# A change to a kernel

A Trainium2 kernel in Tile for eight cores. Each change is traced through the code before it is run; then its result is given, and at the end why.

## The inputs

From the reference program:

~~~python
kernel_name = 'mk_sandwich_d1_jaxref_r8_27681c'
~~~

The reference program's inputs, by name, type and shape, before any split over the cores:

~~~text
L0_attn_x: bfloat16 [16, 256, 256]
L0_attn_wq_codes: bfloat16 [256, 2048]
L0_attn_wq_scales: bfloat16 [8, 2048]
L0_attn_bq: bfloat16 [2048]
L0_attn_wk_codes: bfloat16 [256, 2048]
L0_attn_wk_scales: bfloat16 [8, 2048]
L0_attn_bk: bfloat16 [2048]
L0_attn_wv_codes: bfloat16 [256, 2048]
L0_attn_wv_scales: bfloat16 [8, 2048]
L0_attn_bv: bfloat16 [2048]
L0_attn_wo_codes: bfloat16 [2048, 256]
L0_attn_wo_scales: bfloat16 [64, 256]
L0_attn_bo: bfloat16 [256]
L0_ffn_gate_weight: bfloat16 [64, 256]
L0_ffn_Wg: bfloat16 [64, 176, 256]
L0_ffn_Wu: bfloat16 [64, 176, 256]
L0_ffn_Wd: bfloat16 [64, 256, 176]
L0_ffn_Sg: bfloat16 [352, 256]
L0_ffn_Su: bfloat16 [352, 256]
L0_ffn_Sd: bfloat16 [256, 352]
~~~

## The kernel

This version passes the check below.

~~~python
import math
import concourse.bass as bass
from concourse import mybir
from concourse.libnrt import PhysicalAddress
from concourse.masks import make_identity
from concourse.replica_groups import get_dma_mask_from_physical, logical_to_physical_core_id
FP = mybir.dt.float32
BF = mybir.dt.bfloat16
U32 = mybir.dt.uint32
I32 = mybir.dt.int32
I16 = mybir.dt.int16
ALU = mybir.AluOpType
ACT = mybir.ActivationFunctionType
AX = mybir.AxisListType
PSUM = bass.MemoryType.PSUM
DRAM = bass.MemoryType.DRAM
RG = [list(range(8))]
NH = 16
def route_to_rank0(tc, cc, sem, dst, src):
    for arm in tc.SwitchCoreId([mybir.EngineType.Pool]):
        rank = arm.logical % 8
        base = arm.logical - rank
        phys = [logical_to_physical_core_id(base + r, arm.node_id_4) for r in range(8)]
        masks = [get_dma_mask_from_physical(phys[r], phys[0]) for r in range(1, 8)]
        if rank:
            to = PhysicalAddress.from_phys(phys[0])
            cc.remote_dma(dst[:, rank - 1], src, remote_sem=sem, pid=to.pnc, routing_id=to.rid, dma_engine_mask=masks[rank - 1])
        else:
            cc.wait_inc(sem, sum(bin(m).count("1") for m in masks), acquire=[dst])
EPS = 1e-5
def input_shard_spec():
    a = ("core_a", "core_b", "hbm")
    return {
        "L0_ffn_Wg": (a, None, None),
        "L0_ffn_Wu": (a, None, None),
        "L0_ffn_Wd": (a, None, None),
    }
def kernel(tc, ins, outs):
    nc = tc.nc
    out = outs[0]
    pid = nc.partition_id()
    V, S, G, T = nc.vector, nc.scalar, nc.gpsimd, nc.tensor
    dma = nc.sync.dma_start
    x = ins["L0_attn_x"]
    SCALE = 1.0 / math.sqrt(128.0)
    with (
        tc.sbuf_pool(name="per", bufs=1) as per,
        tc.tile_pool(name="wk", bufs=2) as wk,
        tc.tile_pool(name="dr", bufs=1, space=DRAM) as dr,
    ):
        raw_cm = tc.tile_pool(name="raw", bufs=1, side="right")
        raw = raw_cm.__enter__()
        pa_cm = tc.tile_pool(name="pa", bufs=1)
        pa = pa_cm.__enter__()
        ps_cm = tc.tile_pool(name="ps", bufs=2, space=PSUM)
        ps = ps_cm.__enter__()
        def psg(shape, dt=FP, name="g"):
            return ps.tile(shape, dt, tag="g", bufs=3, name=name)
        def pss(shape, dt=FP, name="s"):
            return ps.tile(shape, dt, tag="s", bufs=2, name=name)
        xt = per.tile([128, 4, 256], BF, name="xt")
        for i2 in range(2):
            dma(
                out=xt[:, 2 * i2 : 2 * i2 + 2, :],
                in_=x[bass.ds(pid + 8 * i2, 1)].rearrange("b (t p) d -> p (b t) d", p=128),
            )
        wqkv = {n: [] for n in "qkv"}
        scq = {n: [] for n in "qkv"}
        braw = per.tile([48, 128], BF, name="braw")
        for hg in range(4):
            cs = slice(hg * 512, hg * 512 + 512)
            for n in "qkv":
                w = pa.tile([128, 2, 512], BF, name=f"w{n}{hg}")
                sc = pa.tile([128, 512], BF, tag="sc", bufs=12, name="sc")
                q = nc.scalar.dma_start if hg == 0 and n != "v" else dma
                q(out=w[:], in_=ins[f"L0_attn_w{n}_codes"].rearrange("(p k) f -> p k f", k=2)[:, :, cs])
                sv = ins[f"L0_attn_w{n}_scales"][:, cs]
                (nc.scalar.dma_start if hg == 0 and n == "q" else dma)(out=sc[:], in_=sv.unsqueeze(1).to_broadcast([8, 16, 512]))
                wqkv[n].append(w)
                scq[n].append(sc)
            if hg == 0:
                for i, n in enumerate("qkv"):
                    dma(out=braw[16 * i : 16 * i + 16], in_=ins[f"L0_attn_b{n}"].rearrange("(h d) -> h d", d=128))
        wo = per.tile([128, 16, 256], BF, name="wo")
        dma(out=wo[:], in_=ins["L0_attn_wo_codes"].rearrange("(k p) f -> p k f", p=128))
        sv = ins["L0_attn_wo_scales"].rearrange("(k b) f -> b k f", b=4)
        wosc = pa.tile([128, 16, 256], BF, name="wosc")
        for b in range(4):
            dma(out=wosc[32 * b : 32 * b + 32], in_=sv[b : b + 1].to_broadcast([32, 16, 256]))
        bo = per.tile([1, 256], BF, name="bo")
        dma(out=bo[:], in_=ins["L0_attn_bo"].rearrange("(o f) -> o f", o=1))
        gwr = per.tile([64, 256], BF, name="gwr")
        dma(out=gwr[:], in_=ins["L0_ffn_gate_weight"][:, :])
        sgr = raw.tile([88, 4, 256], BF, name="sgr")
        sur = raw.tile([88, 4, 256], BF, name="sur")
        sdr = raw.tile([128, 2, 352], BF, name="sdr")
        dma(out=sgr[:], in_=ins["L0_ffn_Sg"].rearrange("(k p) f -> p k f", p=88))
        dma(out=sur[:], in_=ins["L0_ffn_Su"].rearrange("(k p) f -> p k f", p=88))
        dma(out=sdr[:], in_=ins["L0_ffn_Sd"].rearrange("(k p) f -> p k f", p=128))
        wgr = raw.tile([88, 16, 256], BF, name="wgr")
        wur = raw.tile([88, 16, 256], BF, name="wur")
        wdr = raw.tile([128, 16, 176], BF, name="wdr")
        dma(out=wgr[:], in_=ins["L0_ffn_Wg"].rearrange("e (k p) f -> p (e k) f", p=88))
        dma(out=wur[:], in_=ins["L0_ffn_Wu"].rearrange("e (k p) f -> p (e k) f", p=88))
        dma(out=wdr[:], in_=ins["L0_ffn_Wd"].rearrange("e (k p) f -> p (e k) f", p=128))
        def rstd_of(mv, n, name):
            r = wk.tile([128, n], FP, tag="rstd", name=name)
            V.tensor_scalar(r[:], mv[:, :, 1], EPS, None, ALU.add)
            G.tensor_tensor(r[:], r[:], mhalf[:, 0:n], ALU.pow)
            return r
        def normed(dst, src, mv, r):
            nm = wk.tile([128, 1], FP, tag="nm", name="nm")
            V.scalar_tensor_tensor(nm[:], mv[:, 1, 0:1], -1.0, r[:, 1:2], ALU.mult, ALU.mult)
            S.activation(dst[:, 1, :], src[:, 1, :], ACT.Identity, bias=nm[:], scale=r[:, 1:2])
            V.tensor_scalar(dst[:, 0, :], src[:, 0, :], mv[:, 0, 0:1], r[:, 0:1], ALU.subtract, ALU.mult)
        def stats(mv, i, src):
            st = wk.tile([128, 6], FP, tag="bst", bufs=4, name="bst")
            V.bn_stats(st[:], src)
            V.bn_aggr(mv[:, i, :], st[:])
        def deq(n, hg, eng):
            w = wqkv[n][hg]
            eng.tensor_tensor(w[:], w[:], scq[n][hg][:].unsqueeze(1).to_broadcast([128, 2, 512]), ALU.mult)
        ms = tc.manual_schedule()
        ms.__enter__()
        mhalf = per.tile([128, 4], FP, name="mhalf")
        G.memset(mhalf[:], -0.5)
        ident = per.tile([128, 128], BF, name="ident")
        make_identity(nc, ident[:])
        xn = per.tile([128, 4, 256], BF, name="xn")
        xT = per.tile([128, 2, 512], BF, name="xT")
        mvx = []
        for b in range(2):
            mv0 = wk.tile([128, 2, 2], FP, tag="mv", name="mv0")
            for tt in range(2):
                stats(mv0, tt, xt[:, 2 * b + tt, :])
            mvx.append((mv0, rstd_of(mv0, 2, "r0")))
        deq("q", 0, V)
        for b in range(2):
            mv0, r0 = mvx[b]
            pt = psg([128, 2, 256], BF, name="xTp")
            for tt in range(2):
                t = 2 * b + tt
                V.tensor_scalar(xn[:, t, :], xt[:, t, :], mv0[:, tt, 0:1], r0[:, tt : tt + 1], ALU.subtract, ALU.mult)
                for k in range(2):
                    T.transpose(pt[:, k, tt * 128 : tt * 128 + 128], xn[:, t, :].rearrange("p (c k) -> p k c", k=2)[:, k, :], ident[:])
            S.copy(xT[:, :, b * 256 : b * 256 + 256], pt[:])
            if b == 0:
                deq("k", 0, V)
                bqk = per.tile([128, 48], FP, name="bqk")
                bt = psg([128, 48], BF, name="bTp")
                T.transpose(bt[:], braw[:], ident[0:48, 0:48])
                V.tensor_copy(bqk[:], bt[:])
                deq("v", 0, V)
        bvT = per.tile([128, 16], BF, name="bvT")
        V.tensor_copy(bvT[:], bqk[:, 32:48])
        for hg in range(1, 4):
            deq("v", hg, G)
        identf = ones = tri = onesE = pcol_i = pcol = colE = colJ = row_i = row = selE = sel = HM = colH = selX = hi_pos = row0 = ioH = ioL = jq = gtab = gown = cf = coef = allx = yd = zz = A2 = None
        def const_side():
            nonlocal identf, ones, tri, onesE, pcol_i, pcol, colE, colJ, row_i, row, selE, sel, HM, colH, selX, hi_pos, row0, ioH, ioL, jq, gtab, gown, cf, coef, allx, yd, zz, A2
            identf = per.tile([128, 128], FP, name="identf")
            make_identity(nc, identf[:])
            ones = per.tile([128, 128], BF, name="ones")
            G.memset(ones[:], 1.0)
            yield
            tri = per.tile([128, 128], BF, name="tri")
            G.affine_select(out=tri[:], in_=ones[:], pattern=[[1, 128]], compare_op=ALU.is_ge, fill=0.0, base=0, channel_multiplier=-1)
            onesE = per.tile([128, 63], BF, name="onesE")
            G.memset(onesE[:], 0.0)
            yield
            G.memset(onesE[:, 31:32], 1.0)
            pcol_i = per.tile([128, 1], I32, name="pcol_i")
            G.iota(pcol_i[:], pattern=[[0, 1]], base=0, channel_multiplier=1)
            pcol = per.tile([128, 1], FP, name="pcol")
            yield
            G.tensor_copy(pcol[:], pcol_i[:])
            def fiota(name, shape, pattern, base=0, dt=FP, rr=None, **kw):
                t = per.tile(shape, dt, name=name)
                G.iota(t[:] if rr is None else t[:].rearrange(rr, **kw), pattern=pattern, base=base, channel_multiplier=0, allow_small_or_imprecise_dtypes=True)
                return t
            colE = fiota("colE", [128, 128], [[0, 16], [1, 8]], rr="p (q e) -> p q e", e=8)
            colJ = fiota("colJ", [128, 128], [[1, 16], [0, 8]], rr="p (q e) -> p q e", e=8)
            row_i = per.tile([128, 2], I32, name="row_i")
            yield
            V.tensor_scalar(row_i[:, 0:1], pcol_i[:], 7, None, ALU.bitwise_and)
            V.tensor_scalar(row_i[:, 1:2], pcol_i[:], 3, None, ALU.logical_shift_right)
            row = per.tile([128, 2], FP, name="row")
            G.tensor_copy(row[:], row_i[:])
            yield
            selE = per.tile([128, 128], BF, name="selE")
            V.tensor_scalar(selE[:], colE[:], row[:, 0:1], None, ALU.is_equal)
            sel = per.tile([128, 128], BF, name="sel")
            V.scalar_tensor_tensor(sel[:], colJ[:], row[:, 1:2], selE[:], ALU.is_gt, ALU.mult)
            yield
            HM = per.tile([96, 12, 8], BF, name="HM")
            colH = fiota("colH", [96, 96], [[1, 12], [0, 8]], rr="p (q e) -> p q e", e=8)
            V.tensor_scalar(HM[:].rearrange("p a b -> p (a b)"), colH[:], row[0:96, 1:2], None, ALU.is_equal)
            yield
            selX = per.tile([96, 8, 8], BF, name="selX")
            V.tensor_copy(selX[:], selE[0:96, 0:8].unsqueeze(1).to_broadcast([96, 8, 8]))
            hi_pos = per.tile([96, 1], FP, name="hi_pos")
            V.tensor_scalar(hi_pos[:], row[0:96, 1:2], 0.5, None, ALU.is_gt)
            yield
            V.tensor_scalar(selX[:, 0, :], selX[:, 0, :], hi_pos[:], None, ALU.mult)
            row0 = per.tile([96, 1], FP, name="row0")
            V.tensor_scalar(row0[:], pcol[0:96], 0.5, None, ALU.is_lt)
            ioH = fiota("ioH", [128, 96], [[1, 12], [0, 8]], dt=I16, rr="p (q e) -> p q e", e=8)
            yield
            ioL = fiota("ioL", [128, 64], [[1, 8], [0, 8]], dt=I16, rr="p (q e) -> p q e", e=8)
            jq = [fiota(f"jq{hb}", [128, 16, 64], [[128, 16], [0, 64]], base=128 + 2048 * hb, dt=BF) for hb in range(2)]
            gtab = fiota("gtab", [32, 8, 4], [[2, 8], [16, 2], [1, 2]], rr="p r (a b) -> p r a b", b=2)
            gown = per.tile([32, 4], FP, name="gown")
            V.tensor_copy(gown[:].rearrange("p (o f) -> p o f", o=1), gtab[:, bass.ds(pid, 1), :])
            yield
            cf = per.tile([32, 4], BF, name="cf")
            V.tensor_scalar(cf[:], gown[:], pcol[0:32], None, ALU.is_gt)
            coef = per.tile([32, 4, 128], BF, name="coef")
            G.tensor_copy(coef[:], cf[:].unsqueeze(2).to_broadcast([32, 4, 128]))
            yield
            allx = dr.tile([4224, 320], BF, name="allx")
            yd = [dr.tile([4224, 256], BF, name=f"yd{c}") for c in range(2)]
            zz = per.tile([128, 320], BF, name="zz")
            G.memset(zz[:], 0.0)
            yield
            dma(out=allx[0:128, :], in_=zz[:])
            [dma(out=y[:].rearrange("(a p) f -> p a f", p=128), in_=zz[:, 0:256].unsqueeze(1).to_broadcast([128, 33, 256])) for y in yd]
            A2 = per.tile([8, 96], FP, name="A2")
            G.memset(A2[:], 0.0)
            yield
        oT = per.tile([128, NH, 512], BF, name="oT")
        qk_t = {}
        v_t = {}
        on_t = {}
        vvs = [pa.tile([128, 2, 4, 132], BF, name=f"vv{i}") for i in range(3)]
        for vv in vvs:
            V.memset(vv[:, :, :, 128:129], 1.0)
        def qk_head(b, hg, j):
            if j == 0:
                qk_t[b, hg] = pa.tile([128, 2, 4, 256], BF, tag="qk", bufs=3, name="qk")
            h = hg * 4 + j
            p = psg([128, 2, 256])
            for i, n in enumerate("qk"):
                for k in range(2):
                    T.matmul(p[:, i, :], wqkv[n][hg][:, k, j * 128 : j * 128 + 128], xT[:, k, b * 256 : b * 256 + 256], start=(k == 0), stop=(k == 1))
            for i in range(2):
                if i == 1 and j % 2 == 1:
                    V.tensor_scalar(qk_t[b, hg][:, i, j, :], p[:, i, :], bqk[:, 16 * i + h : 16 * i + h + 1], None, ALU.add)
                else:
                    S.activation(qk_t[b, hg][:, i, j, :], p[:, i, :], ACT.Identity, bias=bqk[:, 16 * i + h : 16 * i + h + 1])
        def v_tile(b, hg, tt):
            if tt == 0:
                v_t[b, hg] = vvs[(b * 4 + hg) % 3]
            t = 2 * b + tt
            p = psg([128, 512])
            for k in range(2):
                T.matmul(p[:], xT[:, k, t * 128 : t * 128 + 128], wqkv["v"][hg][:, k, :], start=(k == 0), stop=(k == 1))
            V.tensor_copy(v_t[b, hg][:, tt, :, 0:128], p[:].rearrange("p (h d) -> p h d", d=128))
        def qkv(b, hg):
            return [lambda j=j: qk_head(b, hg, j) for j in range(4)] + [lambda tt=tt: v_tile(b, hg, tt) for tt in range(2)]
        def scores(b, hg, jp):
            pT = pa.tile([128, 2, 2, 256], BF, tag="pT", bufs=3, name="pT")
            qk = qk_t[b, hg]
            for jj in range(2):
                sp = pss([128, 2, 256], name="sp")
                for kt in range(2):
                    T.matmul(sp[:, kt, :], qk[:, 1, jp * 2 + jj, kt * 128 : kt * 128 + 128], qk[:, 0, jp * 2 + jj, :], start=True, stop=True)
                S.activation(pT[:, jj], sp[:], ACT.Exp, scale=SCALE)
            return pT
        def av(b, hg, jp, pT, qt):
            vt = v_t[b, hg]
            if jp == 0 and qt == 0:
                on_t[b, hg] = wk.tile([128, 2, 4, 128], BF, tag="on", bufs=2, name="on")
            on = on_t[b, hg]
            op = ps.tile([128, 2, 129], FP, tag="o", bufs=2, name="op")
            for jj in range(2):
                for kt in range(2):
                    T.matmul(op[:, jj, :], pT[:, jj, kt, qt * 128 : qt * 128 + 128], vt[:, kt, jp * 2 + jj, 0:129], start=(kt == 0), stop=(kt == 1))
            rec = wk.tile([128, 2, 1], FP, tag="rec", bufs=4, name="rec")
            V.reciprocal(rec[:], op[:, :, 128:129])
            V.tensor_tensor(on[:, qt, jp * 2 : jp * 2 + 2, :], op[:, :, 0:128], rec[:].to_broadcast([128, 2, 128]), ALU.mult)
        def otr(b, hg):
            on = on_t[b, hg]
            for qt in range(2):
                tp = psg([128, 4, 128], BF, name="oTp")
                for j in range(4):
                    T.transpose(tp[:, j, :], on[:, qt, j, :], ident[:])
                c0 = b * 256 + qt * 128
                (S.copy if qt == 0 else V.tensor_copy)(oT[:, hg * 4 : hg * 4 + 4, c0 : c0 + 128], tp[:])
        zrow = per.tile([1, 512], BF, name="zrow")
        V.memset(zrow[:], 0.0)
        bo2 = per.tile([1, 2, 2, 256], BF, name="bo2")
        def out_bias():
            pb_ = psg([1, 256], name="bvo")
            for h in range(NH):
                T.matmul(pb_[:], bvT[:, h : h + 1], wo[:, h, :], start=(h == 0), stop=(h == NH - 1))
            bf = wk.tile([1, 2, 256], FP, tag="bf", bufs=1, name="bf")
            V.tensor_tensor(bf[:, 0, :], pb_[:], bo[:], ALU.add)
            V.tensor_copy(bo2[:, 0, 0, :], bf[:, 0, :])
            V.tensor_tensor(bf[:, 1, :], bf[:, 0, :], bo2[:, 0, 0, :], ALU.subtract)
            V.tensor_copy(bo2[:, 1, 0, :], bf[:, 1, :])
            V.tensor_copy(bo2[:, :, 1, :], bo2[:, :, 0, :])
        ap_t = {}
        def oproj(b, h0, h1):
            if h0 == 0:
                ap_t[b] = ps.tile([128, 2, 256], FP, tag="ap", bufs=1, name="ap")
                T.matmul(ap_t[b][:].rearrange("p a f -> p (a f)"), ones[0:1, :], zrow[:], start=True, stop=False)
            for h in range(h0, h1):
                for tt in range(2):
                    t = 2 * b + tt
                    T.matmul(ap_t[b][:, tt, :], oT[:, h, t * 128 : t * 128 + 128], wo[:, h, :], start=False, stop=False)
            if h1 == NH:
                for i in range(2):
                    T.matmul(ap_t[b][:].rearrange("p a f -> p (a f)"), ones[0:1, :], bo2[:, i].rearrange("p a f -> p (a f)"), start=False, stop=(i == 1))
        x1 = per.tile([128, 4, 256], FP, name="x1")
        xw = per.tile([128, 4, 320], BF, name="xw")
        xbT = per.tile([128, 2, 512], BF, name="xbT")
        mask = per.tile([128, 4, 64], BF, name="mask")
        wts = per.tile([128, 4, 64], FP, name="wts")
        gT = per.tile([128, 2, 64], FP, name="gT")
        mall = [per.tile([128, 8, 128], BF, name=f"mall{b}") for b in range(2)]
        def gate_weights():
            gst = wk.tile([64, 6], FP, tag="gst", name="gst")
            V.bn_stats(gst[:], gwr[:])
            gmv = wk.tile([64, 2], FP, tag="gmv", name="gmv")
            V.bn_aggr(gmv[:], gst[:])
            gwc = wk.tile([64, 256], FP, tag="gwc", bufs=1, name="gwc")
            V.tensor_scalar(gwc[:], gwr[:], gmv[:, 0:1], None, ALU.subtract)
            yield
            pt = psg([128, 2, 64], FP, name="gTp")
            for k in range(2):
                T.transpose(pt[:, k, :], gwc[:, k * 128 : k * 128 + 128], identf[0:64, 0:64])
            S.copy(gT[:], pt[:])
        def post(b):
            t0 = 2 * b
            ts = slice(t0, t0 + 2)
            p = ap_t[b]
            mv = wk.tile([128, 2, 2], FP, tag="mv", name="mv")
            for tt in range(2):
                stats(mv, tt, p[:, tt, :])
            r = rstd_of(mv, 2, "ra")
            yield
            normed(x1[:, ts, :], p, mv, r)
            for tt in range(2):
                V.tensor_add(x1[:, t0 + tt, :], x1[:, t0 + tt, :], xt[:, t0 + tt, :])
            yield
            xfT = wk.tile([128, 2, 256], FP, tag="xfT", bufs=1, name="xfT")
            pt = psg([128, 2, 256], FP, name="x1Tp")
            for k in range(2):
                for tt in range(2):
                    T.transpose(pt[:, k, tt * 128 : tt * 128 + 128], x1[:, t0 + tt, k * 128 : k * 128 + 128], identf[:])
            S.copy(xfT[:], pt[:])
            yield
            mv2 = wk.tile([128, 2, 2], FP, tag="mv2", name="mv2")
            for tt in range(2):
                stats(mv2, tt, x1[:, t0 + tt, :])
            r2 = rstd_of(mv2, 2, "rb")
            yield
            lg = psg([128, 2, 64], name="lg")
            for tt in range(2):
                for k in range(2):
                    T.matmul(lg[:, tt, :], xfT[:, k, tt * 128 : tt * 128 + 128], gT[:, k, :], start=(k == 0), stop=(k == 1))
            nmx = wk.tile([128, 2], FP, tag="nmx", name="nmx")
            V.tensor_reduce(nmx[:], lg[:], AX.X, ALU.max, negate=True)
            V.tensor_tensor(nmx[:], nmx[:], r2[:], ALU.mult)
            yield
            ex = wk.tile([128, 2, 64], FP, tag="ex", name="ex")
            sm = wk.tile([128, 2], FP, tag="sm", name="sm")
            for tt in range(2):
                S.activation(ex[:, tt, :], lg[:, tt, :], ACT.Exp, bias=nmx[:, tt : tt + 1], scale=r2[:, tt : tt + 1], accum_out=sm[:, tt : tt + 1])
            yield
            gm = wk.tile([128, 2, 8], FP, tag="gm", name="gm")
            V.tensor_reduce(gm[:], ex[:].rearrange("p t (g e) -> p t g e", e=8), AX.X, ALU.max)
            gs = wk.tile([128, 2, 8], FP, tag="gs", name="gs")
            gk = wk.tile([128, 2, 8], FP, tag="gk", name="gk")
            for tt in range(2):
                V.max(gs[:, tt, :], gm[:, tt, :])
            V.tensor_tensor(gk[:], gm[:], gs[:, :, 2:3].to_broadcast([128, 2, 8]), ALU.is_ge)
            em = wk.tile([128, 2, 64], FP, tag="em", name="em")
            V.tensor_tensor(
                em[:].rearrange("p t (g e) -> p t g e", e=8), ex[:].rearrange("p t (g e) -> p t g e", e=8),
                gk[:].unsqueeze(3).to_broadcast([128, 2, 8, 8]), ALU.mult,
            )
            es = wk.tile([128, 2, 8], FP, tag="es", name="es")
            for tt in range(2):
                V.max(es[:, tt, :], em[:, tt, :])
            V.tensor_tensor(mask[:, ts, :], em[:], es[:, :, 5:6].to_broadcast([128, 2, 64]), ALU.is_ge)
            with tc.collective(replica_groups=RG, shared_outs=[mall[b][:]], sems=1) as cc:
                (rsem,) = cc.sems
                inc = cc.remote_dma_broadcast_einops(mall[b][:], mask[:, ts, :].rearrange("p t e -> p (t e)"), remote_sem=rsem, repeat="R p f -> S p R f")
                cc.wait_inc(rsem, inc, acquire=[mall[b][:]])
            rs = wk.tile([128, 2], FP, tag="rs", name="rs")
            V.reciprocal(rs[:], sm[:])
            V.tensor_tensor(wts[:, ts, :], ex[:], mask[:, ts, :], ALU.mult)
            V.tensor_tensor(wts[:, ts, :], wts[:, ts, :], rs[:].unsqueeze(2).to_broadcast([128, 2, 64]), ALU.mult)
            V.tensor_copy(xw[:, ts, 256:320], wts[:, ts, :])
            for tt in range(2):
                V.tensor_scalar(xw[:, t0 + tt, 0:256], x1[:, t0 + tt, :], mv2[:, tt, 0:1], r2[:, tt : tt + 1], ALU.subtract, ALU.mult)
            ax = allx[128 + b * 2048 : 128 + b * 2048 + 2048, :].rearrange("(r i p) f -> r i p f", r=8, i=2)
            with tc.collective(replica_groups=RG, shared_outs=[ax], sems=1) as cc:
                (rsem,) = cc.sems
                inc = cc.remote_dma_broadcast_einops(ax, xw[:, ts, :], remote_sem=rsem, repeat="R p i f -> S R i p f")
                cc.wait_inc(rsem, inc, acquire=[ax])
            yield
            pt = psg([128, 2, 256], BF, name="xbTp")
            for k in range(2):
                for tt in range(2):
                    T.transpose(pt[:, k, tt * 128 : tt * 128 + 128], xw[:, t0 + tt, k * 128 : k * 128 + 128], ident[:])
            S.copy(xbT[:, :, b * 256 : b * 256 + 256], pt[:])
            yield
        totB = [per.tile([128, 128], BF, name=f"totB{hb}") for hb in range(2)]
        A = [per.tile([96, 2, 12, 8], BF, name=f"A{hb}") for hb in range(2)]
        lv = [per.tile([128, 8], FP, name=f"lv{hb}") for hb in range(2)]
        def route(hb):
            m8 = wk.tile([128, 16, 8], BF, name="m8", tag="m8", bufs=1)
            V.tensor_copy(m8[:], mall[hb][:].rearrange("p r (i e) -> p (r i) e", e=64)[:, :, bass.ds(pid * 8, 8)])
            m8f = m8[:].rearrange("p q e -> p (q e)")
            pp = psg([128, 128], name="totp")
            T.matmul(pp[:], m8f, ones[:], start=True, stop=True)
            V.tensor_copy(totB[hb][:], pp[:])
            yield
            pos = psg([128, 128], name="pos")
            T.matmul(pos[:], tri[:], m8f, start=True, stop=False)
            if hb == 1:
                T.matmul(pos[:], totB[0][:], selE[:], start=False, stop=False)
            T.matmul(pos[:], totB[hb][:], sel[:], start=False, stop=True)
            yield
            code = wk.tile([128, 3, 128], I16, name="code", tag="code", bufs=1)
            V.tensor_tensor(code[:, 0, :], pos[:], m8f, ALU.mult)
            V.tensor_scalar(code[:, 1, :], code[:, 0, :], 3, None, ALU.logical_shift_right)
            V.tensor_scalar(code[:, 2, :], code[:, 0, :], 7, None, ALU.bitwise_and)
            yield
            H = wk.tile([128, 16, 12, 8], BF, name="H", tag="H", bufs=1)
            L = wk.tile([128, 16, 2, 64], BF, name="L", tag="L", bufs=1)
            Lo = wk.tile([128, 16, 64], BF, name="Lo", tag="Lo", bufs=1)
            V.tensor_tensor(
                Lo[:].rearrange("p q (l e) -> p q l e", e=8),
                code[:, 2, :].rearrange("p (q e) -> p q e", e=8).unsqueeze(2).to_broadcast([128, 16, 8, 8]),
                ioL[:].rearrange("p (h e) -> p h e", e=8).unsqueeze(1).to_broadcast([128, 16, 8, 8]), ALU.is_equal,
            )
            yield
            V.tensor_tensor(
                H[:], code[:, 1, :].rearrange("p (q e) -> p q e", e=8).unsqueeze(2).to_broadcast([128, 16, 12, 8]),
                ioH[:].rearrange("p (h e) -> p h e", e=8).unsqueeze(1).to_broadcast([128, 16, 12, 8]), ALU.is_equal,
            )
            V.tensor_scalar(L[:, :, 0, :], Lo[:], pcol[:], None, ALU.mult)
            V.tensor_tensor(L[:, :, 1, :], jq[hb][:], Lo[:], ALU.mult)
            yield
            tk = psg([96, 2, 64], name="tk")
            for q in range(16):
                T.matmul(
                    tk[:].rearrange("p a b -> p (a b)"), H[:, q].rearrange("p a b -> p (a b)"), L[:, q].rearrange("p a b -> p (a b)"),
                    start=(q == 0), stop=(q == 15),
                )
            yield
            mq = wk.tile([128, 16, 8], FP, name="mq", tag="mq", bufs=1)
            V.tensor_tensor(mq[:], m8[:], jq[hb][:, :, 0:8], ALU.mult)
            V.tensor_reduce(lv[hb][:], mq[:].rearrange("p q e -> p e q"), AX.X, ALU.max)
            tkm = wk.tile([96, 2, 8, 8], FP, name="tkm", tag="tkm", bufs=1)
            V.tensor_tensor(
                tkm[:], tk[:].rearrange("p a (l e) -> p a l e", e=8),
                selX[:].unsqueeze(1).to_broadcast([96, 2, 8, 8]), ALU.mult,
            )
            tr = wk.tile([96, 2, 8], FP, name="tr", tag="tr")
            V.tensor_reduce(tr[:], tkm[:], AX.X, ALU.add)
            V.tensor_tensor(
                A[hb][:], tr[:].unsqueeze(2).to_broadcast([96, 2, 12, 8]),
                HM[:].unsqueeze(1).to_broadcast([96, 2, 12, 8]), ALU.mult,
            )
            yield
        units = [(b, hg, jp) for b in range(2) for hg in range(4) for jp in range(2)]
        order = [(b, hg) for b in range(2) for hg in range(4)]
        pTs = {}
        side = []
        def advance(n=1):
            for _ in range(n):
                while side:
                    try:
                        next(side[0])
                        break
                    except StopIteration:
                        side.pop(0)
        def side0():
            for n, _ in enumerate(post(0)):
                yield
                if n in (0, 1, 3, 6):
                    yield
        for i, f in enumerate(qkv(0, 0)):
            f()
            if i == 1:
                deq("q", 1, V)
            if i == 3:
                deq("k", 1, V)
        side.append(const_side())
        todo = []
        for u in range(18):
            if u < 16:
                b, hg, jp = units[u]
                if jp == 0:
                    n = u // 2 + 1
                    todo = qkv(*order[n]) if n < 8 else []
                pTs[u] = scores(b, hg, jp)
                if todo:
                    todo[0 if jp == 0 else 2]()
                    todo[4 + jp]()
            if u >= 3 and u % 2 == 1:
                otr(*order[(u - 3) // 2])
            advance()
            if 1 <= u < 17:
                av(*units[u - 1], pTs[u - 1], 0)
            if u < 16 and todo:
                todo[1 if jp == 0 else 3]()
            if 1 <= u < 17:
                av(*units[u - 1], pTs[u - 1], 1)
            if u >= 3 and u % 2 == 1:
                ob_, ohg = order[(u - 3) // 2]
                oproj(ob_, 4 * ohg, 4 * ohg + 4)
            if u in (0, 2):
                deq("q", u // 2 + 2, V)
                deq("k", u // 2 + 2, V)
            if 2 <= u < 6:
                c = u - 2
                V.tensor_tensor(wo[:, 4 * c : 4 * c + 4], wo[:, 4 * c : 4 * c + 4], wosc[:, 4 * c : 4 * c + 4], ALU.mult)
            if u == 6:
                out_bias()
            if u == 7:
                gws = gate_weights()
                next(gws)
            if u == 8:
                next(gws, None)
            if u == 9:
                advance(100)
                side.append(side0())
            advance()
            if u in (2, 3):
                advance(2)
            if u == 16:
                advance(100)
                r0 = route(0)
                next(r0)
                next(r0)
                next(r0)
        tbl = per.tile([1, 1], FP, name="tbl")
        V.memset(tbl[:], 0.0)
        p1 = post(1)
        next(p1)
        pa_cm.__exit__(None, None, None)
        pb_cm = tc.tile_pool(name="pb", bufs=1, reuse_waits="tile")
        pb = pb_cm.__enter__()
        wgT = pb.tile([128, 8, 2, 176], BF, name="wgT")
        wuT = pb.tile([128, 8, 2, 176], BF, name="wuT")
        wdT = pb.tile([88, 8, 2, 256], BF, name="wdT")
        sgT = pb.tile([128, 2, 352], BF, name="sgT")
        suT = pb.tile([128, 2, 352], BF, name="suT")
        sdT = pb.tile([88, 4, 256], BF, name="sdT")
        def fill_gu(raw, dst, e):
            pt = pss([128, 2, 2, 176], BF, name="wTp")
            for ee in range(2):
                for k in range(2):
                    for m in range(2):
                        T.transpose(pt[:, ee, k, m * 88 : m * 88 + 88], raw[:, (e + ee) * 2 + m, k * 128 : k * 128 + 128], ident[0:88, 0:88])
            S.copy(dst[:, e : e + 2], pt[:])
        def fill_d(e):
            pt = pss([88, 2, 2, 256], BF, name="wdTp")
            for ee in range(2):
                for m in range(2):
                    for k in range(2):
                        T.transpose(pt[:, ee, m, k * 128 : k * 128 + 128], wdr[:, (e + ee) * 2 + k, m * 88 : m * 88 + 88], ident[:])
            S.copy(wdT[:, e : e + 2], pt[:])
        def fill_s(raw, dst):
            pt = pss([128, 2, 352], BF, name="sTp")
            for k in range(2):
                for m in range(4):
                    T.transpose(pt[:, k, m * 88 : m * 88 + 88], raw[:, m, k * 128 : k * 128 + 128], ident[0:88, 0:88])
            S.copy(dst[:], pt[:])
        def fill_sd():
            pt = pss([88, 4, 256], BF, name="sdTp")
            for m in range(4):
                for k in range(2):
                    T.transpose(pt[:, m, k * 128 : k * 128 + 128], sdr[:, k, m * 88 : m * 88 + 88], ident[:])
            S.copy(sdT[:], pt[:])
        hs = pb.tile([88, 4, 512], BF, name="hs")
        def fill_shared(m):
            gp = pss([88, 512], name="sgp")
            up = pss([88, 512], name="sup")
            for dst, w in ((gp, sgT), (up, suT)):
                for k in range(2):
                    T.matmul(dst[:], w[:, k, m * 88 : m * 88 + 88], xbT[:, k, :], start=(k == 0), stop=(k == 1))
            sg = pb.tile([88, 512], FP, tag="ssg", name="ssg", bufs=2)
            S.activation(sg[:], gp[:], ACT.Silu)
            V.tensor_tensor(hs[:, m, :], sg[:], up[:], ALU.mult)
        fills = [lambda e=e, r=r, d=d: fill_gu(r, d, e) for e in range(0, 8, 2) for r, d in ((wgr, wgT), (wur, wuT))]
        fills += [lambda: fill_s(sgr, sgT), lambda: fill_s(sur, suT)]
        fills += [lambda e=e: fill_d(e) for e in range(0, 8, 2)] + [fill_sd]
        def fill(n):
            for _ in range(n):
                if fills:
                    fills.pop(0)()
        def shared_all():
            for m in range(4):
                fill_shared(m)
        def totals():
            tq = pss([32, 64], name="tq")
            for q in range(32):
                hb, j = q // 16, q % 16
                mq = mall[hb][:].rearrange("p r (i e) -> p (r i) e", e=64)
                T.matmul(tq[:], onesE[:, 31 - q : 63 - q], mq[:, j, :], start=(q == 0), stop=(q == 31))
            tqs = pb.tile([32, 64], BF, name="tqs")
            V.tensor_copy(tqs[:], tq[:])
            return tqs
        woT = pb.tile([64, 512], BF, name="woT")
        def overflow(tqs):
            po = pss([128, 4, 64], name="po")
            for t in range(4):
                T.matmul(po[:, t, :], coef[:, t, :], tqs[:], start=True, stop=False)
                T.matmul(po[:, t, :], tri[:], mask[:, t, :], start=False, stop=True)
            wov = pb.tile([128, 4, 64], BF, name="wov")
            V.scalar_tensor_tensor(wov[:].rearrange("p t e -> p (t e)"), po[:].rearrange("p t e -> p (t e)"), 95.5, wts[:].rearrange("p t e -> p (t e)"), ALU.is_gt, ALU.mult)
            pt = pss([64, 512], BF, name="woTp")
            for t in range(4):
                T.transpose(pt[:, t * 128 : t * 128 + 128], wov[:, t, :], ident[:])
            S.copy(woT[:], pt[:])
        next(r0)
        next(r0)
        fill(2)
        next(p1)
        next(r0)
        next(p1)
        fill(1)
        next(p1)
        for _ in r0:
            pass
        next(p1)
        next(p1)
        S.activation(tbl[:], tbl[:], ACT.Silu)
        fill(3)
        next(p1)
        fill(2)
        r1 = route(1)
        next(r1)
        next(r1)
        next(p1)
        fill(1)
        next(r1)
        next(r1)
        next(r1)
        fill(3)
        for _ in r1:
            pass
        fill(1)
        nE = psg([8, 1], name="nEp")
        T.matmul(nE[:], selE[:, 0:8], totB[0][:, 0:1], start=True, stop=False)
        T.matmul(nE[:], selE[:, 0:8], totB[1][:, 0:1], start=False, stop=True)
        V.tensor_max(lv[0][:], lv[0][:], lv[1][:])
        V.tensor_scalar(lv[0][:], lv[0][:], pcol[:], None, ALU.add)
        lvT = psg([8, 128], name="lvT")
        T.transpose(lvT[:], lv[0][:], identf[:])
        lm = pb.tile([8, 1], FP, name="lm")
        V.tensor_reduce(lm[:], lvT[:], AX.X, ALU.max)
        V.scalar_tensor_tensor(A2[:, 0:1], nE[:], 95.5, lm[:], ALU.is_gt, ALU.mult)
        ixp = psg([96, 2, 8], name="ixp")
        for g in range(2):
            for hb in range(2):
                for a in range(2):
                    T.matmul(ixp[:, g, :], A[hb][:, a].rearrange("p a b -> p (a b)"), selE[0:96, 0:8], start=(hb == 0 and a == 0), stop=(g == 0 and hb == 1 and a == 1))
        T.matmul(ixp[:, 1, :], A2[:], identf[0:8, 0:8], start=False, stop=True)
        e1 = pb.tile([96, 16], FP, name="e1")
        ixf = ixp[:].rearrange("p a b -> p (a b)")
        V.scalar_tensor_tensor(e1[:], ixf, 0.5, pcol[0:96].to_broadcast([96, 16]), ALU.is_lt, ALU.mult)
        idx = pb.tile([96, 2, 8], U32, name="idx")
        V.tensor_tensor(idx[:].rearrange("p a b -> p (a b)"), ixf, e1[:], ALU.add)
        lt = pb.tile([64, 256], BF, name="lt")
        gts = []
        for e in range(8):
            gt = pb.tile([96, 320], BF, tag="gt", bufs=8, name="gt")
            G.indirect_dma_start(out=gt[:], out_offset=None, in_=allx[:], in_offset=bass.IndirectOffsetOnAxis(ap=idx[:, 1, e : e + 1], axis=0), bounds_check=4223, oob_is_err=False)
            gts.append(gt)
        fill(20)
        raw_cm.__exit__(None, None, None)
        pl_cm = tc.tile_pool(name="pl", bufs=1, reuse_waits="tile", side="right")
        pl = pl_cm.__enter__()
        tqs = totals()
        ob = pb.tile([96, 8, 256], BF, name="ob")
        wt8 = pb.tile([96, 8], FP, name="wt8")
        chain = [0, 1, 0, 1, 0, 1, 1, 1]
        xeTs, acs = {}, {}
        def exp_in(e):
            pt = psg([128, 2, 96], BF, name="geT")
            for k in range(2):
                T.transpose(pt[:, k, :], gts[e][:, k * 128 : k * 128 + 128], ident[0:96, 0:96])
            xeTs[e] = pb.tile([128, 2, 96], BF, tag="xeT", bufs=3, name="xeT")
            V.tensor_copy(xeTs[e][:], pt[:])
            V.tensor_scalar(wt8[:, e : e + 1], gts[e][:, 256:320].rearrange("p (g j) -> p g j", j=8)[:, bass.ds(pid, 1), e], row0[:], None, ALU.max)
        def exp_mid(e):
            gu = pss([88, 2, 2, 96], name="gu")
            for a, w in ((0, wgT), (1, wuT)):
                for m in range(2):
                    for k in range(2):
                        T.matmul(gu[:, a, m, :], w[:, e, k, m * 88 : m * 88 + 88], xeTs[e][:, k, :], start=(k == 0), stop=(k == 1))
            sg = pb.tile([88, 2, 96], FP, tag="sg", bufs=3, name="sg")
            S.activation(sg[:], gu[:, 0], ACT.Silu)
            acs[e] = pb.tile([88, 2, 96], BF, tag="ac", bufs=3, name="ac")
            V.tensor_tensor(acs[e][:], sg[:], gu[:, 1], ALU.mult)
        def exp_out(e):
            dp = psg([96, 256], name="dp")
            for m in range(2):
                T.matmul(dp[:], acs[e][:, m, :], wdT[:, e, m, :], start=(m == 0), stop=(m == 1))
            S.activation(ob[:, e, :], dp[:], ACT.Copy, scale=wt8[:, e : e + 1])
            G.indirect_dma_start(out=yd[chain[e]][:], out_offset=bass.IndirectOffsetOnAxis(ap=idx[:, 0, e : e + 1], axis=0), in_=ob[:, e, :], in_offset=None, bounds_check=4223, compute_op=ALU.add)
        ya = [[pb.tile([128, 8, 2, 256], BF, name=f"ya{c}{i2}") for i2 in range(2)] for c in range(2)]
        def push(cc, sem, c, i2):
            ysrc = yd[c][128 + i2 * 2048 : 128 + i2 * 2048 + 2048, :].rearrange("(s i p) f -> s i p f", s=8, i=2)
            return cc.remote_dma_broadcast_einops(ya[c][i2][:], ysrc, remote_sem=sem, rearrange="R S i p f -> S p R i f")
        def exchange(c, halves):
            with tc.collective(replica_groups=RG, shared_outs=[ya[c][i2][:] for i2 in halves], sems=1) as cc:
                (rsem,) = cc.sems
                inc = sum(push(cc, rsem, c, i2) for i2 in halves)
                cc.wait_inc(rsem, inc, acquire=[ya[c][i2][:] for i2 in halves])
        for i in range(10):
            if i < 8:
                exp_in(i)
            if 1 <= i < 9:
                exp_mid(i - 1)
            if i >= 2:
                exp_out(i - 2)
            if i == 7:
                exchange(0, (0, 1))
        shared_all()
        overflow(tqs)
        with tc.collective(replica_groups=RG, shared_outs=[lt[:]], sems=1) as cc:
            (rsem,) = cc.sems
            inc = cc.remote_dma_broadcast_einops(lt[:], ob[0:1, :, :], remote_sem=rsem, repeat="R p e f -> S (R e) (p f)")
            cc.wait_inc(rsem, inc, acquire=[lt[:]])
        yps = []
        for i2 in range(2):
            yp = ps.tile([128, 2, 256], FP, tag="o", bufs=2, name="yp")
            yps.append(yp)
            T.matmul(yp[:].rearrange("p a b -> p (a b)"), ones[0:1, :], zrow[:], start=True, stop=False)
            for tt in range(2):
                t = 2 * i2 + tt
                for m in range(4):
                    T.matmul(yp[:, tt, :], hs[:, m, t * 128 : t * 128 + 128], sdT[:, m, :], start=False, stop=False)
        res = pb.tile([128, 4, 256], BF, name="res")
        allr = [pl.tile([128, 7, 2, 256], BF, name=f"allr{i2}") for i2 in range(2)]
        for a in allr:
            V.memset(a[:], 0.0)
        with tc.collective(replica_groups=RG, shared_outs=[*(a[:] for a in allr), *(a[:] for a in ya[1])], sems=4) as cc:
            for i2 in range(2):
                inc = push(cc, cc.sems[2 + i2], 1, i2)
                cc.wait_inc(cc.sems[2 + i2], inc, acquire=[ya[1][i2][:]])
            for i2 in range(2):
                yp = yps[i2]
                for tt in range(2):
                    t = 2 * i2 + tt
                    T.matmul(yp[:, tt, :], woT[:, t * 128 : t * 128 + 128], lt[:], start=False, stop=False)
                for c in range(2):
                    for rr in range(8):
                        T.matmul(yp[:].rearrange("p a f -> p (a f)"), ident[:], ya[c][i2][:, rr].rearrange("p a f -> p (a f)"), start=False, stop=(c == 1 and rr == 7))
                mv = wk.tile([128, 2, 2], FP, tag="mv", name="mvy")
                for tt in range(2):
                    stats(mv, tt, yp[:, tt, :])
                r = rstd_of(mv, 2, "ry")
                yn = pb.tile([128, 2, 256], FP, tag="yn", name="yn", bufs=2)
                normed(yn[:], yp, mv, r)
                for tt in range(2):
                    t = 2 * i2 + tt
                    V.tensor_add(res[:, t, :], yn[:, tt, :], x1[:, t, :])
                ar = allr[i2][:]
                for hf in range(2):
                    dma(out=out[8 * i2, hf * 128 : hf * 128 + 128, :], in_=res[:, 2 * i2 + hf, :])
                route_to_rank0(tc, cc, cc.sems[i2], ar, res[:, 2 * i2 : 2 * i2 + 2, :])
                for hf in range(2):
                    dma(out=out[8 * i2 + 1 : 8 * i2 + 8, hf * 128 : hf * 128 + 128, :].rearrange("r p d -> p r d"), in_=ar[:, :, hf, :])
        ms.__exit__(None, None, None)
        ps_cm.__exit__(None, None, None)
        pl_cm.__exit__(None, None, None)
        pb_cm.__exit__(None, None, None)
~~~

## The check

Each version is built for the chip and then run in the instruction-level simulator with its race detector on. The run must end, and the outputs must be finite and agree with the reference within bounds. A version can fail by a data race, a semaphore race, a deadlock, NaN or inf, wrong values, a read of memory that it has not written, or a refusal by the build. The simulator fills memory that was never written with NaN and refuses most reads of bytes that still belong to an earlier tile. Tile gives a tile its slot at its first write; tiles of one tag take their slots in the order in which the code first writes them, while other ready work may be reordered; a deadlock over slots is found when the kernel is built. The race detector takes semaphore waits and drains, with what follows from them, as order. Queue order serves between TensorE's matmuls and transposes, except in the row-tile case below; on another engine it does not order a compute instruction's write after an earlier compute instruction's read, whatever the distance. It also counts as data races, when nothing orders them, two engines on one PSUM bank and 32-partition quadrant, reads included; two matmuls from different row tiles of one tiling mode into one bank and quadrant; and two Pool instructions in which different Q7 cores both read or both write the same 16 partitions, the cores being counted from each operand's start partition. A wait on an engine's compute instruction covers its earlier compute instructions. Most reads of SBUF or PSUM bytes last written under another tensor's name are refused, padding included.

## Change 1, to the kernel above

~~~diff
--- before.py
+++ after.py
@@ -275,9 +275,55 @@
             for jj in range(2):
                 for kt in range(2):
                     T.matmul(op[:, jj, :], pT[:, jj, kt, qt * 128 : qt * 128 + 128], vt[:, kt, jp * 2 + jj, 0:129], start=(kt == 0), stop=(kt == 1))
-            rec = wk.tile([128, 2, 1], FP, tag="rec", bufs=4, name="rec")
-            V.reciprocal(rec[:], op[:, :, 128:129])
-            V.tensor_tensor(on[:, qt, jp * 2 : jp * 2 + 2, :], op[:, :, 0:128], rec[:].to_broadcast([128, 2, 128]), ALU.mult)
+            rec = recs[b][:, (hg * 2 + jp) * 2 + qt]
+            V.reciprocal(rec, op[:, :, 128:129])
+            V.tensor_tensor(on[:, qt, jp * 2 : jp * 2 + 2, :], op[:, :, 0:128], rec.to_broadcast([128, 2, 128]), ALU.mult)
+        recs = [per.tile([128, 16, 2, 1], FP, name=f"recs{b}") for b in range(2)]
+        def row_sums_safe(b):
+            rv = recs[b][:].rearrange("p u j o -> p (u j o)")
+            lo = wk.tile([128, 32], FP, tag="glo", bufs=1, name="glo")
+            V.tensor_scalar(lo[:], rv, 1e25, None, ALU.is_lt)
+            okb = wk.tile([128, 32], BF, tag="gok", bufs=1, name="gok")
+            V.scalar_tensor_tensor(okb[:], rv, 1e-30, lo[:], ALU.is_gt, ALU.mult)
+            op = psg([1, 32], name="okp")
+            T.matmul(op[:], ones[:, 0:1], okb[:], start=True, stop=True)
+            okn = wk.tile([1, 1], FP, tag="gokn", bufs=1, name="gokn")
+            V.tensor_reduce(okn[:], op[:], AX.X, ALU.add)
+            oki = per.tile([1, 1], I32, name=f"oki{b}")
+            V.tensor_copy(oki[:], okn[:])
+            return oki
+        def redo(b, oki):
+            ok = nc.values_load(oki[0:1, 0:1], engines=GE, min_val=0, max_val=4096)
+            with tc.If(ok != 4096):
+                for hg in range(4):
+                    for f in qkv(b, hg):
+                        f()
+                    on = wk.tile([128, 2, 4, 128], BF, tag="on", bufs=2, name="on")
+                    on_t[b, hg] = on
+                    qk, vt = qk_t[b, hg], v_t[b, hg]
+                    for j in range(4):
+                        for qt in range(2):
+                            sp = pss([128, 256], name="sq")
+                            T.matmul(sp[:], qk[:, 0, j, qt * 128 : qt * 128 + 128], qk[:, 1, j, :], start=True, stop=True)
+                            nm = wk.tile([128, 1], FP, tag="nmq", name="nmq")
+                            V.tensor_reduce(nm[:], sp[:], AX.X, ALU.max, negate=True)
+                            V.tensor_scalar(nm[:], nm[:], SCALE, None, ALU.mult)
+                            P = wk.tile([128, 256], BF, tag="Pq", name="Pq")
+                            S.activation(P[:], sp[:], ACT.Exp, scale=SCALE, bias=nm[:])
+                            pp = psg([128, 2, 128], BF, name="PTp")
+                            for kt in range(2):
+                                T.transpose(pp[:, kt, :], P[:, kt * 128 : kt * 128 + 128], ident[:])
+                            PT = wk.tile([128, 2, 128], BF, tag="PTq", name="PTq")
+                            V.tensor_copy(PT[:], pp[:])
+                            op = ps.tile([128, 129], FP, tag="o", bufs=2, name="opq")
+                            for kt in range(2):
+                                T.matmul(op[:], PT[:, kt, :], vt[:, kt, j, 0:129], start=(kt == 0), stop=(kt == 1))
+                            rec = wk.tile([128, 1], FP, tag="recq", name="recq")
+                            V.reciprocal(rec[:], op[:, 128:129])
+                            V.tensor_scalar(on[:, qt, j, :], op[:, 0:128], rec[:], None, ALU.mult)
+                    otr(b, hg)
+                oproj(b, 0, NH)
+        GE = (mybir.EngineType.PE, mybir.EngineType.Activation, mybir.EngineType.DVE)
         def otr(b, hg):
             on = on_t[b, hg]
             for qt in range(2):
@@ -302,7 +348,8 @@
         ap_t = {}
         def oproj(b, h0, h1):
             if h0 == 0:
-                ap_t[b] = ps.tile([128, 2, 256], FP, tag="ap", bufs=1, name="ap")
+                if b not in ap_t:
+                    ap_t[b] = ps.tile([128, 2, 256], FP, tag="ap", bufs=1, name="ap")
                 T.matmul(ap_t[b][:].rearrange("p a f -> p (a f)"), ones[0:1, :], zrow[:], start=True, stop=False)
             for h in range(h0, h1):
                 for tt in range(2):
@@ -529,6 +576,9 @@
                 next(gws, None)
             if u == 9:
                 advance(100)
+                oki0 = row_sums_safe(0)
+            if u == 10:
+                redo(0, oki0)
                 side.append(side0())
             advance()
             if u in (2, 3):
@@ -539,6 +589,9 @@
                 next(r0)
                 next(r0)
                 next(r0)
+            if u == 16:
+                oki1 = row_sums_safe(1)
+        redo(1, oki1)
         tbl = per.tile([1, 1], FP, name="tbl")
         V.memset(tbl[:], 0.0)
         p1 = post(1)
~~~

### Trace

**Step 1. Hunks in order.**
- `av`: `rec` becomes a slice of `recs[b]` ([128,16,2,1] FP, pool `per`). The wk tag `rec` goes.
- `row_sums_safe`: wk tags `glo`, `gok`, `gokn`; one `g` PSUM tile `okp` [1,32]; `oki{b}` I32 in `per`.
- `redo`: `values_load` on PE, Activation and DVE, then a `tc.If` body using tags `qk`, `on`, `g`, `s`, `o`, the `vvs` tiles, `oT`, `ap_t[b]`, and new tags `nmq`, `Pq`, `PTq`, `recq`.
- `oproj`: `ap_t[b]` is created once per b.
- Loop: `oki0` at u=9, `redo(0)` and the `side0` append at u=10, `oki1` at u=16, `redo(1)` after the loop.

**Step 2. Are all of `recs[b]` written before they are read?** The index is `(hg*2+jp)*2+qt`. First trip: 0 and 1. Middle, hg=2, jp=0: 8 and 9. Last, hg=3, jp=1: 14 and 15. `av` runs on `units[u-1]`, so batch 0 ends at u=8 with units[7], and batch 1 ends at u=16 with units[15]. `row_sums_safe(0)` is called at u=9 and `row_sums_safe(1)` late in u=16, after both `av` calls. All 16 entries exist. The slice has shape [128,2,1], matching `op[:, :, 128:129]`, and its broadcast to [128,2,128] is as before. The names `recs`, `GE` and `otr` are bound before any of these functions is called.

**Step 3. Does the count reach 4096?** `okb` is 1 where the reciprocal lies between 1e-30 and 1e25. The matmul has K=128, stationary `ones[:,0:1]`, moving [128,32]; it gives 32 sums of 128, and the reduction gives 4096, exact in fp32 and inside `max_val=4096`. The matmul is a single group with `start=True` in its own bank, and the reduction has one PSUM input, which VectorE may take. For the branch to be taken a row sum must exceed about 1e30 or fall below 1e-25. The kernel forms exp without subtracting a maximum from normalised x; nothing printed suggests such sums. `ones` comes from `const_side` and is already used by `oproj` at u=3. On these inputs the body is expected to be jumped over.

**Step 4. What would the body damage at u=10?** `todo` there is `qkv(1,2)`. `v_tile(1,2,0)` has just filled half of `vvs[6%3]=vvs[0]`, and (1,1) lives in `vvs[2]` for `av` at u=11. The body would write vvs[0], [1], [2], [0]. A taken branch would therefore give batch 1 wrong V data. This is a real fault in the fallback, but step 3 leaves it unmet.

**Step 5. Can the body find slots?** Even untaken it must build.
- Tag `qk` has 3 slots: (1,1) is held until scores at u=11, (1,2) is half written, and (1,0) was last read by scores at u=9. One is free. In the body (0,0) is read out before (0,1) is first written, so that slot can serve all four tiles if slots come from a pool of free ones. A strict rotation would need (1,1) on the second tile and would stick.
- Tag `on` has 2 slots: (1,0) waits for `otr` at u=11, and (0,3) was released at u=9. Again one slot cycles.
- `g`, `s` and `o` hold nothing that a later line must still read: `bvo`, `gTp` and the ops are consumed.

Tile allocates from a free pool, so this closes for the If body.

**Step 6. Does the late `side0` upset `ap`, which has one buffer?** `side0` adds empty yields after n=0, 1, 3 and 6. Before: stats at u=9 end, empty at u=10 middle, `normed` at u=10 end, and `oproj(1,0,4)` at u=11. Now: stats at u=10 end, empty at u=11 middle, `oproj(1,0,4)` at u=11, and `normed(x1[:, ts, :], p, mv, r)` at u=11 end. The first write of `ap_t[1]` is thus written before the last reads of `ap_t[0]`. The slot can be freed only by lines further down.

Is it a cycle? TensorE would stop at the zero-row matmul of `oproj(1,...)`. `normed` needs `mv` and `r`, both from u=10, and runs on VectorE and ScalarE. Those engines' earlier work at u=11 (exponentials, `qk_head` copies, `v_tile`, `av`, `otr` copies) needs only matmuls issued before that `oproj`. The two adds need `xt`. Nothing there waits on the stopped matmul, so with a separate order per engine it is a stall. If `tc.manual_schedule()` fixed one order across all engines, the allocator would report a deadlock; its definition is not printed. Since other ready work may be reordered around a slot wait, the stall reading is favoured, without certainty.

**Step 7. Does the rest of `side0` still fit?** It takes twelve advances. `lg` now falls at u=14 middle and `ex` at u=14 end. `todo` is empty at u=14, so no `g` tile comes between. The mask broadcast falls at u=15 middle. At u=16 the middle `advance()` finishes `side0`, before `route(0)` reads `mall[0]`.

**Step 8. `redo(1)`.** It follows `oproj(1,12,16)` at u=17. `route(0)` has consumed its `pos` tile in its third `next`. All `qk` and `on` tiles are past their readers, and `pa` is still open. `ap_t[1]` is reopened by `start=True` and read by `post(1)` later.

**Step 9. Space and legality.** The added SBUF is about 2.6 KiB per partition: `Pq` and `PTq` 1 KiB each, `recs` 256 bytes, the rest small. The fuller phase, with `pb` and `raw` together, sums to about 201,000 bytes before and about 203,600 after, against about 212,900 usable. PSUM stays at 3+2+2+1=8 banks. The new body names only TensorE, ScalarE and VectorE, the engines in `GE`, so no Pool operand touches PSUM. Its bf16 transposes write even, contiguous runs, the form the Trainium skill's PSUM page gives as landing in place.

**Step 10. Order between engines.** `recs` is written and read on VectorE. The Trainium skill's VectorE page says the pipeline drain does not make a same-engine read after write safe; Tile supplies the semaphores, as for the old `rec`. `oki{b}` has one writer and is never reused. `redo` contains no collective, so cores need not agree on the branch.

**Step 11. Weighing.** Values on the taken path would be wrong, but the path is not expected to run. The riskiest access is the first write of `ap_t[1]` ahead of `normed` on `ap_t[0]`. It closes because `normed` depends only on earlier instructions of the other engines. The forecast is a narrow pass, with a build deadlock over the `ap` slot as the main alternative.

Verdict before the run: it passes the check (chance of passing: 54 in 100).

### Result

The version deadlocked.

~~~text
concourse.bass_interp.DeadlockException: Deadlock detected!
Tile qk_982 (needed by I-981, BassTileConditionalBlock from kernel.py::297) is waiting for a slot of tag 'qk' (without tag= or offset=, a tile's tag is its name) of pool 'pa' (bufs=3); only 2 of that tag's slots are held (by qk_816, qk_936), but this control-flow block can't start until as many are free as its body uses.
If the tiles on a line above must be live at the same time, raise bufs= for their tag or give some of them another tag.
Core 0, ins I-1795, InstBNStats from kernel.py::118 deadlocked waiting for instruction I-1789, InstMatmult from kernel.py::357 to complete in instruction I-1795
Core 0, ins I-1795, InstBNStats from kernel.py::118 deadlocked waiting for instruction I-1790, InstMatmult from kernel.py::357 to complete in instruction I-1795
Core 0, ins I-1795, InstBNStats from kernel.py::118 deadlocked waiting for instruction I-1792, InstMatmult from kernel.py::360 to complete in instruction I-1795
Core 0, ins I-1795, InstBNStats from kernel.py::118 deadlocked waiting for instruction I-981, BassTileConditionalBlock from kernel.py::297 to start in instruction I-1795
Core 0, ins I-1796, InstBNStatsAggregate from kernel.py::119 deadlocked waiting for instruction I-1795, InstBNStats from kernel.py::118 to complete in instruction I-1796
Core 0, ins I-1798, InstBNStats from kernel.py::118 deadlocked waiting for instruction I-1792, InstMatmult from kernel.py::360 to complete in instruction I-1798
Core 0, ins I-1798, InstBNStats from kernel.py::118 deadlocked waiting for instruction I-1795, InstBNStats from kernel.py::118 to start in instruction I-1798
Core 0, ins I-1798, InstBNStats from kernel.py::118 deadlocked waiting for instruction I-1796, InstBNStatsAggregate from kernel.py::119 to start in instruction I-1798
Core 0, ins I-1799, InstBNStatsAggregate from kernel.py::119 deadlocked waiting 
~~~

## Trying a fix

The message says the `tc.If` block I-981 needs tile qk_982, while two of the three `qk` slots are held by qk_816 and qk_936, and the block cannot start until its body's whole need is free. Step 5 counted one free slot as enough. At u=10 batch 1's (1,1) still has scores due at u=11, and (1,2) is half written. Both readers stand after `redo(0, oki0)`, so the block waits for later code; I-1795 waits behind it. The body's `on` has the same slip: (1,0) waits for `otr` at u=11. A repair can give the body storage that the running pipeline never holds; every point inside the loop holds some `qk`. The body also overwrites live `vvs` tiles, and the late `side0` puts `oproj(1, 0, 4)` ahead of `normed`.

~~~diff
--- before.py
+++ after.py
@@ -232,9 +232,9 @@
         v_t = {}
         on_t = {}
-        vvs = [pa.tile([128, 2, 4, 132], BF, name=f"vv{i}") for i in range(3)]
+        vvs = [pa.tile([128, 2, 4, 132], BF, name=f"vv{i}") for i in range(4)]
         for vv in vvs:
             V.memset(vv[:, :, :, 128:129], 1.0)
         def qk_head(b, hg, j):
-            if j == 0:
+            if j == 0 and (b, hg) not in qk_t:
                 qk_t[b, hg] = pa.tile([128, 2, 4, 256], BF, tag="qk", bufs=3, name="qk")
             h = hg * 4 + j
@@ -249,5 +249,5 @@
                     S.activation(qk_t[b, hg][:, i, j, :], p[:, i, :], ACT.Identity, bias=bqk[:, 16 * i + h : 16 * i + h + 1])
         def v_tile(b, hg, tt):
-            if tt == 0:
+            if tt == 0 and (b, hg) not in v_t:
                 v_t[b, hg] = vvs[(b * 4 + hg) % 3]
             t = 2 * b + tt
@@ -297,7 +297,9 @@
             with tc.If(ok != 4096):
                 for hg in range(4):
+                    qk_t[b, hg] = pa.tile([128, 2, 4, 256], BF, tag="qkr", bufs=1, name="qkr")
+                    v_t[b, hg] = vvs[3]
                     for f in qkv(b, hg):
                         f()
-                    on = wk.tile([128, 2, 4, 128], BF, tag="on", bufs=2, name="on")
+                    on = pa.tile([128, 2, 4, 128], BF, tag="onr", bufs=1, name="onr")
                     on_t[b, hg] = on
                     qk, vt = qk_t[b, hg], v_t[b, hg]
@@ -581,4 +583,5 @@
                 redo(0, oki0)
                 side.append(side0())
+                advance(2)
             advance()
             if u in (2, 3):
~~~

The body now takes `qkr`, `onr` and `vvs[3]`, which nothing outside holds, and its `g`, `s` and `o` tiles meet slots whose readers all stand before the block. Within the body each head group is finished before the next begins, so one slot each serves. `advance(2)` brings `normed` back to the end of u=10, before `ap_t[1]`. The `pa` pool grows by 8256 bytes, in the roomier phase. The chief risk is a later fault in the conditional block that the deadlock hid. Chance of passing: 72 in 100.

The patched version passed the check.

The pass confirms that the block can start once its body has slots of its own; this cures the fault. It costs 8256 bytes per partition in `pa`. `side0` still starts at u=10, but `advance(2)` runs its statistics and the empty stage at once. The branch is not expected to be taken on these inputs, so the pass says nothing of the values that the body would give. "every point inside the loop holds some `qk`" is false: at u=16 and u=17 every `qk` tile has been scored. The `vvs[3]` and `advance(2)` hunks were not tested alone, and the patched version was not run on a chip.

## Why change 1 failed

By the message's rule a control-flow block "can't start until as many are free as its body uses". One free slot was less than the body wants; the message prints no figure for that want. The two held tiles fit (1,1) and (1,2), whose remaining scores are written after the block. Before the change no block stood among these tiles: each `qk` tile waited by itself for one slot, and the scores that released it were written earlier in the code.

On a chip. The build stops while the instructions are being ordered, so no program exists and nothing reaches a chip.

The trace in hindsight. Step 5 had the figures and closed wrongly: "so that slot can serve all four tiles if slots come from a pool of free ones" and "Tile allocates from a free pool, so this closes for the If body." It did not check what the block needs before it starts. That tiles can take turns in one slot inside the block holds: in the patched version the body's four `qkr` tiles share one. Tag `on` looked alike, with (1,0) in one of two slots; the message does not name it.

Step 11 named the wrong slot as the main alternative. The patched version puts `normed` back ahead of the first write of `ap_t[1]`, so its pass does not test step 6's reading of that order as a stall.

Step 4's overwriting of `vvs` by a taken branch was real in the code, though the check did not report it. The patched version lacks it, because the body writes `vvs[3]`.

To carry over. When a `tc.If` body creates tiles of a tag that surrounding code also uses, count the slots held at the point where the block starts and whether their last readers come after it. The body's demand for the tiles it creates must be free before entry, so a slot that another tile, not used in the body, holds until code ordered after the block cannot count towards it.
